# A change to a kernel

A Trainium2 kernel in Tile. Each change is traced through the code before it is run; then its result is given, and at the end why.

## The inputs

From the reference program:

~~~python
kernel_name = 'mk_adj_resnorm_d1_adj_64_67bb22'
def setup_inputs(seed: int = 0):
    np.random.seed(seed)
    _w = jnp.asarray
    def _rec_inputs():
        import jax
        import jax.numpy as jnp
        _gk = jax.random.key(seed)
        x = -0.000929 + 1 * jax.random.normal(jax.random.fold_in(_gk, 1), (8, 2048, 64), jnp.float32)
        _w = (1.0 + jnp.arange(2048, dtype=jnp.float32)) ** -0.5
        _w = _w / _w.mean()
        _pij = jnp.clip(0.00390625 * _w[:, None] * _w[None, :], 0.0, 1.0)
        _a = jax.random.uniform(jax.random.fold_in(_gk, 2), (2048, 2048)) < _pij
        adj = _a.astype(jnp.int32)
        return x, adj
    x, adj = _rec_inputs()
    def _L0_gnn_setup():
        import jax, jax.numpy as jnp
        import numpy as np
        NEG = -1e+16
        LN_EPS = 1e-05
        def _gat_layer(h, mask, b):
            scores = jnp.einsum('...nd,...md->...nm', h, h)
            scores = jnp.where(mask, scores, NEG)
            attn = jax.nn.softmax(scores, axis=-1)
            return jnp.einsum('...nm,...md->...nd', attn, h) + b
        key = jax.random.key(seed)
        ks = jax.random.split(key, 6)
        B, N, C, H, D = (8, 2048, 64, 4, 64)
        x = jax.random.normal(ks[0], (B, N, C), dtype=jnp.float32)
        graph = jax.random.randint(ks[1], (N, N), 0, 2, dtype=jnp.int32)
        bnd_h = float(np.sqrt(6.0 / (C + D)))
        Wh = jax.random.uniform(ks[2], (H, D, C), jnp.float32, -bnd_h, bnd_h)
        bh = jnp.zeros((H, D), jnp.float32)
        bnd_o = float(np.sqrt(6.0 / (H * D + D)))
        Wo = jax.random.uniform(ks[3], (D, H * D), jnp.float32, -bnd_o, bnd_o)
        bo = jnp.zeros((D,), jnp.float32)
        gamma = jnp.ones((D,), jnp.float32)
        beta = jnp.zeros((D,), jnp.float32)
        return {'x': x, 'graph': graph, 'Wh': Wh, 'bh': bh, 'Wo': Wo, 'bo': bo, 'gamma': gamma, 'beta': beta}
    _L0_gnn_all = _L0_gnn_setup()
    _L0_gnn_in = {k: v for k, v in _L0_gnn_all.items() if k in ('Wh', 'bh', 'Wo', 'bo', 'gamma', 'beta', )}
    del _L0_gnn_all
    return {
        "x": x,
        "adj": adj,
        "L0_gnn_Wh": _L0_gnn_in["Wh"],
        "L0_gnn_bh": _L0_gnn_in["bh"],
        "L0_gnn_Wo": _L0_gnn_in["Wo"],
        "L0_gnn_bo": _L0_gnn_in["bo"],
        "L0_gnn_gamma": _L0_gnn_in["gamma"],
        "L0_gnn_beta": _L0_gnn_in["beta"],
    }
~~~

## The kernel

This version passes the check below. Parts that the changes do not touch are left out, as marked.

~~~python
from contextlib import ExitStack
import math
import concourse.bass as bass
import concourse.tile as tile
from concourse import mybir
from concourse.masks import make_identity
from concourse._compat import with_exitstack
F32 = mybir.dt.float32
I32 = mybir.dt.int32
BF16 = mybir.dt.bfloat16
U8 = mybir.dt.uint8
U16 = mybir.dt.uint16
AF = mybir.ActivationFunctionType
OP = mybir.AluOpType
# ... lines 15 to 19 left out
HUB = 56
SET = 12
# ... lines 22 to 26 left out
def general_kernel(ctx: ExitStack, tc: tile.TileContext, x, adj, Wh, bh, Wo, bo, gamma, beta, out):
    nc = tc.nc
    B, N, C = x.shape
    H, D, _ = Wh.shape
    P = 128
    NB = N // P
    GI = 2
    GR = GI * P
    NG = NB // GI
    HP = H // 2
    HALF = N // 2
    const = ctx.enter_context(tc.tile_pool(name="const", bufs=1))
    big = ctx.enter_context(tc.tile_pool(name="big", bufs=1))
    epool = ctx.enter_context(tc.tile_pool(name="epool", bufs=4 * GI))
    work = ctx.enter_context(tc.tile_pool(name="work", bufs=1))
    small = ctx.enter_context(tc.tile_pool(name="small", bufs=8))
    psum = ctx.enter_context(tc.tile_pool(name="psum", bufs=2, space=bass.MemoryType.PSUM))
    def slot(dtype, name):
        return epool.tile([P, N], dtype, tag="e", name=name)
# ... lines 46 to 48 left out
    def evacuate(dst, src):
        turn[0] += 1
        if turn[0] % 2:
            nc.scalar.copy(dst, src)
        else:
            nc.vector.tensor_copy(dst, src)
# ... lines 55 to 65 left out
    def load_x(bp):
        st = slot(F32, f"x{bp}").rearrange("p (c b d) -> p c b d", b=2, d=C)
        for b2 in range(2):
            nc.sync.dma_start(out=st[:, :, b2, :], in_=x[2 * bp + b2].rearrange("(c p) d -> p c d", p=P))
        return st
    def transpose_x(bp, st):
        xT[bp] = big.tile([P, N], F32, tag="xT", name=f"xT{bp}", bufs=2)
        for c in range(N // 512):
            p = bank(f"px{bp}_{c}")
# ... lines 75 to 78 left out
    x0 = load_x(0)
# ... lines 80 to 97 left out
    hNs = [big.tile([P, NB, 3, D], F32, name=f"hN{k}") for k in range(2)]
    h2N = big.tile([P, NB, 3, D], F32, name="h2N")
    h2T = big.tile([P, N], F32, name="h2T")
# ... lines 101 to 103 left out
    def load_mask(r):
        st = slot(I32, f"adj{r}")
        nc.sync.dma_start(out=st, in_=adj[r * P:(r + 1) * P, :])
        diag = st[:, r * P:(r + 1) * P]
        nc.vector.tensor_tensor(diag, diag, ident, OP.add)
        bias[r] = const.tile([P, N], BF16, name=f"bias{r}")
        nc.gpsimd.tensor_scalar(bias[r], st, 0.0, NEG, OP.is_le, OP.mult)
    class Unit:
# ... lines 112 to 115 left out
        def prepare(self):
# ... lines 117 to 121 left out
            n, rows = self.n, slice(self.b2 * C, (self.b2 + 1) * C)
            w = whT[rows, self.hp * P:(self.hp + 1) * P]
            xt = xT[self.bp]
            self.hT = big.tile([P, N], F32, tag="hT", name=f"hT{n}")
            for c in range(N // 512):
                p = bank(f"ph{n}_{c}")
# ... lines 128 to 130 left out
            for c in range(NB // 4):
                p = bank(f"pn{n}_{c}")
# ... lines 133 to 139 left out
        def scores(self, g, step):
# ... lines 141 to 143 left out
            if half == 0:
                if r not in bias:
                    load_mask(r)
                for j in range(2):
                    self.E[g, i, j] = (slot(F32, f"e{n}_{g}_{i}_{j}"),
                                       small.tile([P, 2], F32, tag="mx", name=f"mx{n}_{g}_{i}_{j}"))
            ps = [psum.tile([P, HALF], F32, tag="s", name=f"s{n}_{g}_{step}_{j}") for j in range(2)]
            for c in range(HALF // 512):
                for j in range(2):
                    rows = slice(j * D, (j + 1) * D)
# ... lines 154 to 156 left out
            cols = slice(half * HALF, (half + 1) * HALF)
            for j in range(2):
                e, mx = self.E[g, i, j]
                nc.vector.tensor_tensor_reduce(
                    out=e[:, cols], in0=ps[j], in1=bias[r][:, cols], scale=-1.0,
                    scalar=mx[:, 0:1] if half else FMAX, op0=OP.add, op1=OP.min,
# ... lines 163 to 165 left out
        def values(self, g, between):
            n = self.n
            O = [psum.tile([P, GR], F32, tag=f"o{j}", name=f"o{n}_{g}_{j}", bufs=1) for j in range(2)]
            def turned(m):
                p = bank(f"pt{n}_{g}_{m}")
# ... lines 171 to 174 left out
                t = work.tile([P, 512], F32, tag="et", name=f"et{n}_{g}_{m}", bufs=2)
                if m % 8 in (1, 4, 7):
                    nc.vector.tensor_copy(t, p)
                else:
                    nc.scalar.copy(t, p)
                return t
            t = None
            for m in range(NB):
# ... lines 183 to 186 left out
                ahead = turned(m + 1) if m + 1 < NB else None
                for j in range(2):
                    nc.tensor.matmul(O[j], self.hN[:, m, j:j + 2, :].rearrange("p a d -> p (a d)"),
                                     t[:, j * GR:(j + 1) * GR], start=(m == 0), stop=(m == NB - 1))
# ... lines 191 to 194 left out
            lo, hi = slice(0, D), slice(D, 2 * D)
            rz = work.tile([P, GR], F32, tag="rz", name=f"rz{n}_{g}")
            z = work.tile([P, GR], F32, tag="z", name=f"z{n}_{g}")
# ... lines 198 to 202 left out
            nc.vector.tensor_scalar(z, z, b, None, OP.add)
            nc.vector.scalar_tensor_tensor(z, z, SLOPE, z, OP.mult, OP.max)
            return lambda: self.finish(g, z) if self.second else self.project(g, z)
        def project(self, g, z):
            p = bank(f"pp{self.n}_{g}")
            w = woT[:, self.hp, :]
            rows = slice(self.b2 * D, (self.b2 + 1) * D)
# ... lines 210 to 222 left out
        def finish(self, g, z):
            n, K = self.n, 2 * GI
            p = bank(f"pf{n}_{g}")
# ... lines 226 to 230 left out
            y = work.tile([P, K, D], F32, tag="y", name=f"y{n}_{g}", bufs=2)
            def norm(src, tag):
                st = small.tile([P, 4, K], F32, tag="st", name=f"st{n}_{g}_{tag}", bufs=2)
                sq = work.tile([P, K, D], F32, tag="rz", name=f"sq{n}_{g}_{tag}")
                nc.vector.tensor_reduce(st[:, 0, :], src, AX.X, OP.add)
                nc.vector.tensor_scalar(st[:, 0, :], st[:, 0, :], 1.0 / D, None, OP.mult)
                nc.vector.tensor_tensor(y, src, st[:, 0, :].unsqueeze(2).to_broadcast([P, K, D]), OP.subtract)
                nc.vector.tensor_mul(sq, y, y)
                nc.vector.tensor_reduce(st[:, 1, :], sq, AX.X, OP.add)
                nc.vector.tensor_scalar(st[:, 2, :], st[:, 1, :], 1.0 / D, EPS, OP.mult, OP.add)
# ... lines 241 to 258 left out
    todo = [(u, g) for u in units for g in range(NG)]
    started = False
    rest = None
    xst = None
    for k, (u, g) in enumerate(todo):
        if not started:
            if rest is not None:
                rest()
                rest = None
# ... lines 268 to 271 left out
        v, gv = todo[k + 1] if k + 1 < len(todo) else (None, 0)
# ... lines 273 to 275 left out
        if u.second and u.bp + 1 < B // 2:
            if g == NG - 5:
                xst = load_x(u.bp + 1)
            if g == NG - 3:
                transpose_x(u.bp + 1, xst)
        def between(s):
            nonlocal rest
            if started:
                v.scores(gv, s)
            if s == 1 and rest is not None:
                rest()
                rest = None
        rest = u.values(g, between)
    rest()
@with_exitstack
def fast_kernel(ctx: ExitStack, tc: tile.TileContext, x, adj, Wh, bh, Wo, bo, gamma, beta, out, flag):
    nc = tc.nc
    B, N, C = x.shape
    H, D, _ = Wh.shape
    P = 128
    NB = N // P
    Q = B // 2
    HP = H // 2
    K1 = D + 1
    PW = 2 * K1
    ROW = Q * PW
    PO = 2 * (D + 1)
    NS = (N - HUB) // SET
    NG = NS // 2
    M = SET * H
    GM = 2 * Q * SET
    SEG, KEEP = 8, 32
    FIRST = 60
    NR = (NS + FIRST - 1) // FIRST
    S10 = 10
    HALFN = N // 2
    NHB = (NS + S10 - 1) // S10
    assert NS * SET == N - HUB and NG * 2 == NS and HUB % 4 == 0 and NS % 2 == 0
    const = ctx.enter_context(tc.tile_pool(name="const", bufs=1))
# ... lines 315 to 321 stand in the diff
    def two(name, tag="s", **kw):
        return psum.tile([P, 2, 512], F32, tag=tag, name=name, **kw)
    def half(k):
        return slice(k * 64, (k + 1) * 64)
    def rows_tile(name):
        return rowp.tile([P, Q, PW], F32, tag="rows", name=name)
    def sums(p):
        return slice(p * K1, (p + 1) * K1)
    nc.scalar.preload_act_table_set("natural_log_exp_and_others")
    ident = const.tile([P, P], F32, name="ident")
    make_identity(nc, ident)
    identb = const.tile([P, P], BF16, name="identb")
    nc.vector.tensor_copy(identb, ident)
    share = [const.tile([P, n], F32, name=f"share{k}") for k, n in enumerate([HALFN, HALFN, HALFN, 512, 512, 2 * 456])]
    wnat = share[3][:, :H * C].rearrange("p (h c) -> p h c", h=H)
    whT = early.tile([P, H * D], F32, name="whT")
    gram = early.tile([P, H, P], F32, name="gram")
    wos = share[3][:D, H * C:H * C + H * D]
    woT = early.tile([P, HP, D], F32, name="woT")
    bhp = early.tile([P, HP], F32, name="bhp")
    bob = early.tile([P, 2, D], F32, name="bob")
    gam = const.tile([P, D], F32, name="gam")
    bet = const.tile([P, D], F32, name="bet")
    table1 = dram.tile([N, ROW], F32, name="table1")
    table2 = dram.tile([N, ROW], F32, name="table2")
    NV = (NS + 7) // 8
    rall = const.tile([P, NG + 2, 8], F32, name="rall")
    rall2 = const.tile([P, NV + 1, 8], F32, name="rall2")
    xT = early.tile([P, Q, N], F32, name="xT")
    own = const.tile([P, Q, NS * SET], F32, name="own")
    ownh = const.tile([P, 2, 2 * HUB], F32, name="ownh")
    keysi = const.tile([P, NS], I32, name="keysi")
    index = const.tile([P, NS], I32, name="index")
    mask = const.tile([P, NS, M], U8, name="mask")
    maskh = const.tile([P, NB, HUB * H], U8, name="maskh")
    maskt = const.tile([P, NHB, HUB], U8, name="maskt")
    es = [early.tile([P, 912], F32, name=f"e{k}") for k in range(2)]
    rowts = [early.tile([P, PW], F32, name=f"rowt{k}") for k in range(4)]
    over = const.tile([P, 12], F32, name="over")
    shifts = const.tile([P, 3], F32, name="shifts")
# ... lines 362 to 378 stand in the diff
        nc.sync.dma_start(out=hubraw[k], in_=adj[0:HUB, k * NCH:(k + 1) * NCH])
    for r in range(2):
        nc.sync.dma_start(out=wnat[half(r)], in_=Wh.rearrange("h d c -> d h c"))
    nc.sync.dma_start(out=wos, in_=Wo)
    load_x(1)
    with nc.allow_non_contiguous_dma(reason="a few hundred bytes of parameters"):
        nc.gpsimd.dma_start(out=bhp, in_=bh.rearrange("(q e) d -> (e d) q", e=2))
    for k in range(2):
        nc.gpsimd.dma_start(out=bob[:, k, :], in_=bo.partition_broadcast(P))
    nc.gpsimd.dma_start(out=gam, in_=gamma.partition_broadcast(P))
    nc.gpsimd.dma_start(out=bet, in_=beta.partition_broadcast(P))
    nc.gpsimd.memset(shifts[:, 0:1], -SHIFT1)
# ... lines 391 to 404 stand in the diff
            for r in range(2):
                w = wnat[half(r), h, :]
                nc.tensor.matmul(pw[half(r), r, h * D:(h + 1) * D], w, w, start=True, stop=True)
                nc.tensor.matmul(pw[half(r), r, (H + h) * D:(H + h + 1) * D], w, ident[half(r), half(r)],
                                 start=True, stop=True)
        for r in range(2):
            nc.vector.tensor_copy(gram[half(r), :, half(r)], pw[half(r), r, :H * D].rearrange("c (h e) -> c h e", h=H))
            nc.scalar.copy(whT[half(r), :], pw[half(r), r, H * D:])
        po = two("po")
        for hp in range(HP):
            nc.tensor.matmul(po[:, 0, hp * D:(hp + 1) * D], wos[:, hp * P:(hp + 1) * P], ident[:D, :D], start=True, stop=True)
# ... lines 416 to 419 left out
    def leaky(cat, n, name):
        z = work.tile([P, HP, 2, n], F32, tag="z", name=name, bufs=3)
        for hp in range(HP):
            nc.scalar.activation(z[:, hp], cat[:, :, hp * n:(hp + 1) * n], AF.Identity, bias=bhp[:, hp:hp + 1], scale=1.0)
        return z
    def leak(z):
        f = z.rearrange("p q s n -> p (q s n)")
        nc.vector.scalar_tensor_tensor(f, f, SLOPE, f, OP.mult, OP.max)
    def project(ot, cat, n):
        for hp in range(HP):
            for s in range(2):
                for j in range(2):
                    h = 2 * hp + j
                    nc.tensor.matmul(cat[half(j), s, hp * n:(hp + 1) * n], whT[half(s), h * D:(h + 1) * D],
                                     ot[half(s), h, :], start=True, stop=True)
    spare = own.bitcast(BF16).rearrange("p q n -> p (q n)")
    hubm = spare[:HUB, :N]
    hubs = spare[:HUB, N:N + NS * SET]
# ... lines 438 to 443 left out
    def hub_mask():
        pm = two("pm")
        for m in range(NB):
            nc.tensor.matmul(pm[:, m // 8, (m % 8) * HUB:(m % 8 + 1) * HUB], hubm[:, m * P:(m + 1) * P],
                             identb[:HUB, :HUB], start=True, stop=True)
        for k in range(2):
            nc.vector.tensor_scalar(
                maskh[:, k * 8:(k + 1) * 8, :].rearrange("p m (n h) -> p (m n) h", h=H),
                pm[:, k, :8 * HUB].unsqueeze(2).to_broadcast([P, 8 * HUB, H]), 0.0, 255.0, OP.is_equal, OP.mult)
    def hub_sets(b):
        return b * S10, min(S10, NS - b * S10)
    def hub_by_sets(c):
        k = slice(c * SET // 4, (c + 1) * SET // 4)
        nc.scalar.copy(hubs.rearrange("n (s k) -> n s k", k=SET)[:, :, k],
                       hubm[:, HUB:].rearrange("n (k s) -> n s k", s=NS)[:, :, k])
    def hub_mask_sets():
        pm = two("pms")
# ... lines 461 to 465 left out
        for b0, n in ((0, 9), (9, NHB - 10), (NHB - 1, 1)):
            np_ = hub_sets(b0)[1] * SET
            nc.vector.tensor_scalar(maskt[:np_, b0:b0 + n, :].rearrange("p b n -> p (b n)"),
                                    pm[:np_, b0 // 9, b0 % 9 * HUB:(b0 % 9 + n) * HUB], 0.0, 255.0, OP.is_equal, OP.mult)
    yh = share[5][:, :4 * HUB * H].rearrange("p (t n) -> p t n", t=2)
    def hub_columns():
        py = two("pyh")
# ... lines 473 to 478 left out
    def turn_x(i):
        tp = two(f"px{i}")
        turn(tp[:, 0, :], xrow[i])
        nc.scalar.copy(xT[:, :, i * P:(i + 1) * P], tp[:, 0, :].rearrange("c (q n) -> c q n", q=Q))
    def hub_scores(i, t):
        sp = two(f"sh{i}_{t}")
# ... lines 485 to 495 left out
    hubo = [two(f"oh{t}", "o") for t in range(2)]
    def hub_values(i, t):
        for v in range(2):
            for k in range(2):
                for p in range(2):
                    for u in range(2):
                        c0 = (2 * p + k) * HW + (2 * v + u) * HV
                        nc.tensor.matmul(hubo[t][half(u), v, k * PO + p * K1:k * PO + (p + 1) * K1], es[t][:, c0:c0 + 64],
                                         xrow[i][:, 2 * t + k, sums(p)], start=(i == 0 and k == 0 and p == 0),
                                         stop=(i == NB - 1), skip_group_check=True)
    def hub_end(t):
        op = hubo[t][:, :, :2 * PO].rearrange("a v (k c) -> a v k c", k=2)
        r = rall[:, NG + t, :].rearrange("a (v k p) -> a v k p", v=2, k=2)
        osb = keys[0][:, t * 512:(t + 1) * 512].rearrange("p (v k c) -> p v k c", v=2, k=2)
        nc.vector.reciprocal(r, op[:, :, :, 0:PO:PO - 1])
        nc.vector.tensor_tensor(osb.rearrange("a v k (p c) -> a v k p c", p=2),
                                op[:, :, :, 1:1 + 2 * D].rearrange("a v k (p c) -> a v k p c", p=2),
                                r.unsqueeze(4).to_broadcast([P, 2, 2, 2, D]), OP.mult)
        hub_osb[t] = osb
    def hub_later(t, new):
        n = 2 * HUB
        osb = hub_osb[t]
        def turn_back():
# ... lines 519 to 522 left out
            ot = held["oth", t] = work.tile([P, H, n], F32, tag="ot", name=f"otbh{t}")
            nc.scalar.copy(ot.rearrange("c h (w n) -> c h w n", w=8),
                           pt.rearrange("c (w n) -> c w n", w=8)[:, :, :HV].rearrange("c w (n h) -> c h w n", h=H))
        def through_heads():
            cat = new(f"cath{t}", "C")
            project(held.pop(("oth", t)), cat, n)
            z = held["zh", t] = leaky(cat, n, f"zh{t}")
            leak(z)
        def to_table():
            z = held.pop(("zh", t))
# ... lines 533 to 540 left out
            nc.vector.tensor_tensor(r[:n, 1:1 + P], ph[:n, 1, :P], bob[:n].rearrange("n p d -> n (p d)"), OP.add)
            dst = table2[:HUB, :].rearrange("n (q c) -> q n c", q=Q)
            for k in range(2):
                nc.sync.dma_start(out=dst[2 * t + k], in_=r[k * HUB:(k + 1) * HUB])
        return [turn_back, through_heads, to_table]
    hub_osb = {}
    keys = share[:2]
    cand = share[4][:, :SEG * KEEP]
    best = share[4][:, SEG * KEEP:SEG * KEEP + P]
    ahead = {}
    byset = adj[HUB:, :].rearrange("(k s) m -> k s m", s=NS)
    def load_adj(r, t, m):
# ... lines 553 to 555 left out
        raw = early.tile([120, NCH], I32, tag="raw", name=f"raw{r}_{t}_{m}", bufs=3)
        nc.sync.dma_start(out=raw[:np_], in_=byset[:, s0:s0 + ns, m * NCH:(m + 1) * NCH])
        if m == 0:
            ahead[r, t] = early.tile([120, 2, HALFN + 80], BF16, tag="a", name=f"a{r}_{t}", bufs=5)
# ... lines 560 to 563 left out
        if m == 1:
            c0 = (HUB + s0) // 2
            for h in range(2):
                d = a[:np_, h, c0:c0 + NS // 2 * SET].rearrange("p (k c) -> p k c", k=SET)[:, :, :ns // 2]
                nc.gpsimd.affine_select(out=d, in_=d, pattern=[[-ns, SET], [-2, ns // 2]], base=-h,
                                        channel_multiplier=1, compare_op=OP.not_equal, fill=1.0)
    def powers_of(ns, g):
        return powers[:ns * SET, g * 32:(g + 1) * 32] if ns == S10 else powers6[:ns * SET, g, :]
    last = NS % S10
    powers6 = early.tile([120, 3, 32], BF16, name="powers6")
    if last:
        nc.gpsimd.memset(powers6, 0.0)
    def make_powers6():
        g = in_round[NR - 1] // S10 % 3
# ... lines 578 to 589 stand in the diff
        pk = new(f"pk{r}_{t3}")
        for h in range(2):
            c = (2 * t3 + h) * 32
# ... lines 593 to 602 stand in the diff
        todo = []
        if r == 0:
            nc.gpsimd.memset(cand, 0.0)
        def top(src, dst, last):
            def job():
                nc.vector.max(out=dst, in_=src)
                if not last:
                    nc.vector.match_replace(out=src, in_to_replace=dst, in_values=src, imm_value=-1.0)
            return job
        for j in range(ns):
            for i in range(KEEP // 8):
                k = j * KEEP + i * 8
                todo.append(top(kv[:, j, :], cand[:, k:k + 8], i == KEEP // 8 - 1))
# ... lines 616 to 619 left out
        todo.append(merge)
        for i in range(P // 8):
            todo.append(top(cand, best[:, i * 8:(i + 1) * 8], i == P // 8 - 1))
# ... lines 623 to 625 left out
        def slots():
            nc.vector.tensor_copy(over[:, 2 * r + 1:2 * r + 2], best[:, P - 1:P])
            pb = two(f"pb{r}")[:, 0, :] if r == 0 else bank[0]
# ... lines 629 to 631 left out
            t = work.tile([P, 14, SET], I32, tag="member", name=f"spare{r}").rearrange("p s k -> p (s k)")
            nc.vector.tensor_scalar(index[:, s0:s0 + n_r], keysi[:, s0:s0 + n_r], N - 1, None, OP.bitwise_and)
            nc.vector.tensor_scalar(t[:, :n_r], keysi[:, s0:s0 + n_r], float(N), float(N), OP.is_lt, OP.mult)
            nc.vector.tensor_tensor(index[:, s0:s0 + n_r], index[:, s0:s0 + n_r], t[:, :n_r], OP.add)
        slots.turns = True
        todo.append(slots)
        def members(a, b):
            def job():
                w = b - a
                t = work.tile([P, 14, SET], I32, tag="member", name=f"member{a}")
                nc.vector.tensor_tensor(t[:, :w], keysi[:, a:b].unsqueeze(2).to_broadcast([P, w, SET]),
                                        bits.unsqueeze(1).to_broadcast([P, w, SET]), OP.bitwise_and)
                nc.vector.tensor_scalar(mask[:, a:b, :].rearrange("p s (k h) -> p (s k) h", h=H),
                                        t[:, :w].rearrange("p s k -> p (s k)").unsqueeze(2).to_broadcast([P, w * SET, H]),
                                        0.0, 255.0, OP.is_equal, OP.mult)
# ... lines 647 to 652 stand in the diff
    LEAD = 9
    RING = 4 * LEAD
    def gather(table, s, layer, new):
        t = rows[layer, s] = new(f"g{layer}_{s}")
        bound = {} if layer == 2 and s < RING else dict(bounds_check=N - 1, oob_is_err=False)
        nc.gpsimd.indirect_dma_start(out=t.rearrange("n q c -> n (q c)"), out_offset=None, in_=table,
                                     in_offset=bass.IndirectOffsetOnAxis(ap=index[:, s:s + 1], axis=0), **bound)
    def own_rows(m):
        w = min(4, NS - 4 * m)
        t = held["x", m] = work.tile([P, 2 * GM], F32, tag="xo", name=f"xo{m}", bufs=2)
        src = xT[:, :, HUB:].rearrange("c q (k s) -> c s q k", s=NS)[:, 4 * m:4 * m + w]
        nc.gpsimd.tensor_copy(t[:, :w * 48].rearrange("c (s q k) -> c s q k", s=w, q=Q), src)
    def columns(g, cat):
        n = min(4, NS - 4 * (g // 2)) * 48
        for k in range(2):
            nc.tensor.matmul(cat[:, k, 2 * GM:2 * GM + n], gram[:, g % 2 * 2 + k, :], held["x", g // 2][:, :n], start=True, stop=True)
    def keep_columns(g, cat):
        n = min(4, NS - 4 * (g // 2)) * 48
        if g % 2 == 0:
            held["y", g // 2] = work.tile([P, 2 * GM, H], F32, tag="yg", name=f"y{g // 2}", bufs=2)
        nc.scalar.copy(held["y", g // 2][:, :n, g % 2 * 2:g % 2 * 2 + 2], cat[:, :, 2 * GM:2 * GM + n].rearrange("p a n -> p n a"))
    def scores(g, sp):
        xt = held.pop(("T", 1, g)).rearrange("c j (q n) -> c j q n", q=Q)
# ... lines 676 to 692 left out
    def values(g, op):
        e = es[g % 2]
        rw = [rows.pop((1, 2 * g + j)) for j in range(2)]
# ... lines 696 to 701 left out
    def invert(g, op):
        v = op.rearrange("a j (k c) -> a (j k) c", k=2)[:, :, :2 * (D + 2)].rearrange("a w (s c) -> a w s c", s=2)
        osb = held["o", g] = work.tile([P, 4, 2, D], F32, tag="osb", name=f"osb{g}")
# ... lines 705 to 707 left out
        nc.vector.tensor_tensor(osb, v[:, :, :, 1:K1], r.unsqueeze(3).to_broadcast([P, 4, 2, D]), OP.mult)
    def turned(op):
        return op.rearrange("a j (k c) -> a (j k) c", k=2)[:, :, 2 * (D + 2):2 * (D + 2) + 112]
    def turn_values(g, op):
        osb = held.pop(("o", g))
        for w in range(4):
            nc.tensor.transpose(turned(op)[:, w, :], osb[:112, w].rearrange("a s c -> a (s c)"), ident[:112, :112])
    def keep_values(g, op):
        ot = held["ot", g] = work.tile([P, H, GM], F32, tag="ot", name=f"otb{g}")
        v = turned(op)
        for p in range(2):
            nc.scalar.copy(ot.rearrange("c h (p w n) -> c p h w n", p=2, w=4)[:, p],
                           v[:, :, p * 64:p * 64 + M].rearrange("c w (n h) -> c h w n", h=H))
    def second_maps(g, ph):
        z = held.pop(("z", g))
        for hp in range(HP):
            for p in range(2):
                src = z[:, hp, :, p * 48:(p + 1) * 48].rearrange("k s (w n) -> k s w n", w=4)
                dst = ph[half(p), :].rearrange("k (w s n) -> k s w n", w=4, s=2)
                nc.tensor.matmul(dst, woT[:, hp, :], src, start=(hp == 0), stop=(hp == HP - 1))
    def keep_own(g, ph):
        t = held["own", g] = work.tile([P, GM], F32, tag="own", name=f"own{g}")
# ... lines 730 to 732 left out
    def second_rows(g, pr):
        nc.tensor.transpose(pr, held.pop(("own", g)), ident)
    def keep_rows(g, pr):
        r = rowts[g % 4]
        nc.vector.tensor_tensor(r[:GM, 1:1 + P], pr, bob[:GM].rearrange("n p d -> n (p d)"), OP.add)
        dst = table2[HUB:, :].rearrange("(n s) (q c) -> s q n c", s=NS, q=Q)
        for j in range(2):
            (nc.scalar if j and g >= NG - 2 else nc.sync).dma_start(out=dst[2 * g + j], in_=r[j * 48:(j + 1) * 48])
    xbs = [early.tile([P, 8, D], F32, name=f"xb{k}") for k in range(2)]
    table3 = dram.tile([NV + 1, P, 8 * D], F32, name="table3")
    def nodes(t, v):
        s0 = 8 * v
        b0 = 2 * (t % 2) + t // 2
        def part(ap, a):
# ... lines 747 to 749 left out
        return part
# ... lines 751 to 756 left out
        for k in range(4):
            for a in range(2):
                src, w = nodes(k, v)(x, a)
                p0 = k * 32 + a * SET
                nc.sync.dma_start(out=t[p0:p0 + SET].rearrange("p (f w) c -> p f (w c)", f=2)[:, :, :w * D], in_=src)
    def add_beta(v):
        t = xbs[v % 2]
        nc.gpsimd.tensor_tensor(t, t, bet.unsqueeze(1).to_broadcast([P, 8, D]), OP.add)
        nc.sync.dma_start(out=table3[v], in_=t.rearrange("p b d -> p (b d)"))
    todo = {}
    def more(n):
# ... lines 768 to 775 stand in the diff
    hub_mask()
    hub_columns()
    load_x(2)
    load_x(3)
    picks = []
    def some(n):
        for _ in range(n):
            if picks:
                picks.pop(0)()
    def turns():
        return bool(picks) and getattr(picks[0], "turns", False)
# ... lines 787 to 797 stand in the diff
            nc.gpsimd.memset(over, 0.0)
            for k in range(SET):
                nc.gpsimd.memset(bits[:, k:k + 1], N << k)
            nc.gpsimd.memset(shifts[:, 2:3], EPS)
            nc.gpsimd.memset(ones, 1.0)
            for t in rowts + xbs:
                nc.gpsimd.memset(t, 1.0)
            if last:
                make_powers6()
        for t in range(2):
            hub_scores(i, t)
            if t == 0 and i + 1 < NB:
                turn_x(i + 1)
# ... lines 811 to 836 stand in the diff
        nc.vector.memset(e[:, 768:784], 1.0)
    begin.close()
    psumk = ctx.enter_context(tc.tile_pool(name="psumk", bufs=1, space=bass.MemoryType.PSUM))
    bank = [psumk.tile([P, 512], F32, name=f"bank{k}") for k in range(2)]
    begin = ExitStack()
    psum1 = begin.enter_context(tc.tile_pool(name="psum1", reuse_waits="tile", bufs=1, space=bass.MemoryType.PSUM))
    def one(name, tag):
        return psum1.tile([P, 2, 512], F32, tag=tag, name=name)
    def late_two(name):
        return one(name, "S")
    NU = (NS + 3) // 4
    sets = [list(range(4 * u, min(4 * u + 4, NS))) for u in range(NU)]
    bd = [t.rearrange("p (k q n) -> p k q n", k=4, q=Q) for t in (share[2][:, :512], share[2][:, 512:], share[4])]
    es2 = [t.rearrange("p (b k n) -> p b k n", b=2 * Q, k=4) for t in share[:2]]
    esh = [share[5][:, k * 456:(k + 1) * 456] for k in range(2)]
    ownb = share[3][:, :Q * 2 * HUB].rearrange("c (q p n) -> c q p n", q=Q, p=2)
    linked = maskh[:, 1:10, :].rearrange("p m n -> p (m n)")[:, :NS * SET].rearrange("p (s k) -> p s k", k=SET)
    def spread_own(u):
        w = len(sets[u])
        for p in range(2):
            src = own[half(p), :, sets[u][0] * SET:(sets[u][0] + w) * SET]
            nc.scalar.copy(bd[u % 3][half(p), :w, :, 16 * p:16 * p + SET], src.rearrange("c q (k n) -> c k q n", k=w))
# ... lines 859 to 866 left out
    def link():
        nc.vector.tensor_scalar(index[:, :RING], index[:, :RING], N - 1, None, OP.bitwise_and)
# ... lines 869 to 879 left out
    def hub_scores2(k, sp):
# ... lines 881 to 883 left out
        for q in range(Q):
            if b == NHB:
                keys = ownh[:, q // 2, q % 2 * HUB:(q % 2 + 1) * HUB]
            else:
                keys = own[:, q, b * S10 * SET:b * S10 * SET + n]
            nc.tensor.matmul(sp[:n, q * 2 * HUB:(q + 1) * 2 * HUB], keys, ownb[:, q, :, :].rearrange("c p n -> c (p n)"),
                             start=True, stop=True)
    def hub_lift2(k):
        b = hub_order[k]
        n = HUB if b == NHB else hub_sets(b)[1] * SET
        sp = held.pop(("sh", k))
# ... lines 895 to 900 left out
    def hub_values2(k):
# ... lines 902 to 905 left out
        rw = rows.pop(("h", k))
        for q in range(Q):
            for p in range(2):
                c0 = (2 * q + p) * HUB
                nc.tensor.matmul(oh2[half(p), q * W2 + p:q * W2 + p + K1], e[:n, c0:c0 + 64], rw[:n, q, sums(p)],
                                 start=(first and q == 0), stop=last, skip_group_check=True)
    def hub_step(k, sp):
        if k <= NHB:
            hub_scores2(k, sp)
            hub_lift2(k)
        if 0 < k <= NHB + 1:
# ... lines 917 to 927 stand in the diff
            weigh(i + 1, sp)
        if i >= 1 and slow and len(slow) % 3:
            slow.pop(0)()
        cat = one(f"cat{i}", "C") if i <= NG else None
        if i < NG:
            ph, pr = cat[:, 0, 384:384 + GM], cat[:GM, 1, 384:512]
        else:
            cat = one(f"cat{i}", "S" if i == NG + 1 else "C")
            ph, pr = cat[:, 0, :GM], cat[:GM, 1, :P]
        if 0 <= i - 1 < NG:
            project(held.pop(("ot", i - 1)), cat, GM)
            held["z", i - 1] = leaky(cat, GM, f"z{i - 1}")
        if 0 <= i + 2 < NG:
            t = held["T", 1, i + 2] = work.tile([P, 2, 512], F32, tag="xTg", name=f"xTg{i + 2}", bufs=3)
            for k in range(2):
                nc.scalar.copy(t[:, k, :], bank[k])
        if 0 <= i + 1 < NG:
            lift(i + 1)
        if 0 <= i < NG:
# ... lines 947 to 949 left out
        if 0 <= i + LOOK < NG and i > -3:
            for j in range(2):
                gather(table1, 2 * (i + LOOK) + j, 1, rows_tile)
        if NG - LOOK <= i < NG - 1:
            for j in range(2):
                k = 2 * (i - NG + LOOK) + j
                hub_block(k, rows_tile(f"gh{k}"))
        if i + 6 < NG and i % 2 == 0 and i >= -2:
            own_rows((i + 6) // 2)
        if i >= 60 and i % 2 == 0 and ahead_of_second:
            ahead_of_second.pop(0)()
        if 0 <= (i - 30) // 2 <= NV:
            (add_beta if i % 2 else load_own)((i - 30) // 2)
        if 0 <= i - 1 < NG:
            leak(held["z", i - 1])
        if i >= 0:
            if turns():
                some(1)
            if slow and len(slow) % 3 == 0:
                slow.pop(0)()
            more(1)
            if todo3 and i == todo3[0][0]:
                make_keys(2, todo3.pop(0)[1], late_two)
            if not picks:
                ready = done
            if not picks and not todo3 and done < NS:
                picks = pick(2)
                done = NS
            assert i + 1 + LOOK >= NG or 2 * (i + 1 + LOOK) + 1 < ready
        if 0 <= i - 2 < NG:
# ... lines 980 to 986 stand in the diff
        if 0 <= i - 3 < NG:
            keep_rows(i - 3, pr)
# ... lines 989 to 995 stand in the diff
        if 0 <= i < NG:
            turn_values(i, op)
            keep_values(i, op)
        if 0 <= i + 3 < NG:
            turn(bank[1], rows[1, 2 * (i + 3) + 1])
        if NG - 3 <= i < NG:
            hub_step(i - NG + 3, bank[0])
    for k in range(3, 9):
        hub_step(k, one(f"sh{k}", "OSC"[k % 3])[:, 0, :])
    assert not picks and not pieces and not todo3 and done == NS and not ahead_of_second
    begin.close()
    stage.close()
    late = ctx.enter_context(tc.tile_pool(name="late", reuse_waits="tile", bufs=2))
    psum2 = ctx.enter_context(tc.tile_pool(name="psum2", reuse_waits="tile", bufs=1, space=bass.MemoryType.PSUM))
    def bank2(name, tag, bufs=1):
        return psum2.tile([P, 2, 512], F32, tag=tag, name=name, bufs=bufs)
    xts = [late.tile([P, 2, 512], F32, name=f"xts{k}", bufs=1) for k in range(4)]
    hrows = [late.tile([P, Q, PW], F32, name=f"hrows{k}", bufs=1) for k in range(6)]
    rowt2 = [late.tile([P, Q, PW], F32, name=f"rows2_{k}", bufs=1) for k in range(RING)]
# ... lines 1015 to 1028 left out
    def scores2(u):
        w = len(sets[u])
        sp = bank[0].rearrange("p (k n) -> p k n", k=4)
        for k, s in enumerate(sets[u]):
            xt = held["T", 2, s // 2].rearrange("c j (q n) -> c j q n", q=Q)
            for q in range(Q):
                nc.tensor.matmul(sp[q * 32:(q + 1) * 32, k, :], bd[u % 3][:, k, q, :], xt[:, s % 2, q, :], start=True, stop=True,
                                 tile_position=(0, q * 32))
        e = held["E", u] = late.tile([P, 4, P], F32, tag="eT", name=f"eT{u}", bufs=2)
        nc.scalar.activation(e[:, :w], sp[:, :w], AF.Exp, bias=shifts[:, 1:2], scale=1.0)
    def turn_scores(u):
        w = len(sets[u])
        e = held.pop(("E", u))
# ... lines 1042 to 1045 left out
    def keep_scores(u, a):
        w = len(sets[u])
        te = held.pop(("te", u))
        on = linked[:, sets[u][0]:sets[u][0] + w, :]
        nc.vector.tensor_tensor(es2[a][:, :, :w, a * SET:(a + 1) * SET], te.rearrange("p k (b n) -> p b k n", n=16)[:, :, :w, :SET],
                                on.unsqueeze(1).to_broadcast([P, 2 * Q, w, SET]), OP.mult)
    def values2(op, sets, e, a, more):
        for k, s in enumerate(sets):
            rw = rows.pop((2, s))
            for f in range(2):
                for t in range(4):
                    q, p = 2 * f + t % 2, t // 2
                    nc.tensor.matmul(op[t * 32:(t + 1) * 32, f, k * W2 + p:k * W2 + p + K1], e[:, 2 * q + p, k, :],
                                     rw[:, q, sums(p)], start=(a == 0 and k == 0), stop=(k >= more), skip_group_check=True,
                                     tile_position=(0, t * 32))
    batches = {}
    def norm(name, v, i, vals, dens, nb, store):
# ... lines 1063 to 1067 left out
        row = lambda t: t.unsqueeze(1).to_broadcast([P, nb, D])
# ... lines 1069 to 1071 left out
        def first():
# ... lines 1073 to 1076 left out
            nc.vector.tensor_tensor(y if len(vals.shape) < 4 else y.rearrange("p (f w) d -> p f w d", f=2), vals,
                                    col(r) if len(vals.shape) < 4 else
                                    r.rearrange("p (f w) -> p f w", f=2).unsqueeze(3).to_broadcast([P, 2, nb // 2, D]), OP.mult)
        def act():
            nc.vector.scalar_tensor_tensor(flat(y), flat(y), SLOPE, flat(y), OP.mult, OP.max)
        def mean(k):
            def job():
                nc.vector.tensor_reduce(st[:, k, :], y, AX.X, OP.add)
            return job
        def centre(k):
            def job():
                nc.vector.scalar_tensor_tensor(y, col(st[:, k, :]), -1.0 / D, y, OP.mult, OP.add)
                sqs[k] = late.tile([P, 8, D], F32, tag="sq", name=f"sq{k}_{name}", bufs=4)[:, :nb]
                nc.scalar.square(flat(sqs[k]), flat(y))
            return job
        def var(k):
            def job():
                if at[k] not in batches:
                    batches[at[k]] = late.tile([P, 2, 8], F32, tag="var", name=f"var{at[k]}", bufs=6), []
                t, used = batches[at[k]]
                used.append((k, nb))
                nc.vector.tensor_reduce(t[:, k, :nb], sqs.pop(k), AX.X, OP.add)
            return job
        def scale(k):
            nc.vector.tensor_tensor(y, y, col(batches[at[k]][0][:, k, :nb]), OP.mult)
        def again():
            scale(0)
            nc.vector.tensor_tensor(y, y, row(gam), OP.mult)
            nc.vector.tensor_tensor(y, y, xr[:, :nb], OP.add)
# ... lines 1106 to 1118 left out
    def norm_sets(v, op):
        def store(y):
            for t in range(4):
                for a in range(2):
                    dst, w = nodes(t, v)(out, a)
                    p0 = t * 32 + a * SET
                    queue = nc.sync if v < NV - 1 else (nc.sync, nc.scalar, nc.gpsimd)[(2 * t + a) % 3]
                    queue.dma_start(out=dst, in_=y[p0:p0 + SET].rearrange("p (f w) c -> p f (w c)", f=2)[:, :, :w * D])
# ... lines 1127 to 1135 left out
    def spread(u, parts):
        for k, part in enumerate(parts):
            for t in range(2):
                at = jobs.setdefault((u + k, t), [])
                if k == 0:
                    at[:0] = part[t]
                else:
                    at.extend(part[t])
    def work_on(u, t):
        for job in jobs.pop((u, t), ()):
            job()
    def turn2(u, part):
        for s in part:
# ... lines 1149 to 1152 left out
            nc.scalar.copy(xts[s // 2 % 4][:, s % 2, :], tp)
    tot = late.tile([P, 8], F32, name="tot", bufs=1)
    def range_of(k, r):
        f = r.rearrange("p g k -> p (g k)")
        nc.vector.tensor_reduce(tot[:, 2 * k:2 * k + 1], f, AX.X, OP.add)
# ... lines 1158 to 1160 left out
    def lists_fit():
        nc.vector.tensor_reduce(tot[:, 4:5], over, AX.X, OP.max)
        nc.vector.tensor_scalar(tot[:, 4:5], tot[:, 4:5], float(N), None, OP.is_lt)
    def in_limits():
# ... lines 1165 to 1167 left out
        fl = late.tile([1, 1], I32, name="fl", bufs=1)
# ... lines 1169 to 1171 left out
    for u in range(-3, NU + 5):
# ... lines 1173 to 1189 left out
        for _ in range(2 if u == -3 else 1):
# ... lines 1191 to 1213 left out
    assert not jobs
def gat_kernel(tc: tile.TileContext, x, adj, Wh, bh, Wo, bo, gamma, beta, out):
    nc = tc.nc
    with tc.tile_pool(name="flags", bufs=1, space=bass.MemoryType.DRAM) as pool:
        flag = pool.tile([1, 1], I32, name="flag")
# ... lines 1219 to 1245 left out
~~~

## The check

Each version is built for the chip and then run in the instruction-level simulator with its race detector on. The run must end, and the outputs must be finite and agree with the reference within bounds. A version can fail by a data race, a semaphore race, a deadlock, NaN or inf, wrong values, a read of memory that it has not written, or a refusal by the build. The simulator fills memory that was never written with NaN and refuses most reads of bytes that still belong to an earlier tile. Tile gives a tile its slot at its first write; tiles of one tag take their slots in the order in which the code first writes them, while other ready work may be reordered; a deadlock over slots is found when the kernel is built.

## Change 1, to the kernel above

~~~diff
--- before.py
+++ after.py
@@ -315,7 +315,8 @@
     dram = ctx.enter_context(tc.tile_pool(name="scratch", bufs=1, space=bass.MemoryType.DRAM))
     stage = ExitStack()
     early = stage.enter_context(tc.tile_pool(name="early", bufs=1))
-    rowp = stage.enter_context(tc.tile_pool(name="rowp", bufs=10))
+    ROWS = 10
+    rowp = stage.enter_context(tc.tile_pool(name="rowp", bufs=ROWS))
     work = stage.enter_context(tc.tile_pool(name="work", bufs=2))
     begin = ExitStack()
     psum = begin.enter_context(tc.tile_pool(name="psum", bufs=2, space=bass.MemoryType.PSUM))
@@ -362,17 +363,21 @@
     ones = const.tile([P, 1], F32, name="ones")
     bits = const.tile([P, SET], I32, name="bits")
     xrow = {}
-    def load_x(i):
+    def start_x(i):
         t = xrow[i] = rows_tile(f"x{i}")
         nc.vector.memset(t[:, :, 0:PW:PW - 1], 1.0)
+    def load_x(i):
+        t = xrow[i]
         for p in range(2):
-            nc.scalar.dma_start(out=t[:, :, 1 + p * D:1 + (p + 1) * D],
+            nc.sync.dma_start(out=t[:, :, 1 + p * D:1 + (p + 1) * D],
                                 in_=x[p::2, i * P:(i + 1) * P, :].rearrange("q n c -> n q c"))
     def save_x(i):
         nc.sync.dma_start(out=table1[i * P:(i + 1) * P, :], in_=xrow[i].rearrange("n q c -> n (q c)"))
     NCH = HALFN
     in_round = [min(FIRST, NS - FIRST * r) for r in range(NR)]
     pieces = [(r, t, m) for r in range(NR) for t in range((in_round[r] + S10 - 1) // S10) for m in range(2)]
+    for i in range(ROWS):
+        start_x(i)
     load_x(0)
     hubraw = [early.tile([HUB, NCH], I32, tag="raw", name=f"hubraw{k}", bufs=3) for k in range(2)]
     for k in range(2):
@@ -391,14 +396,24 @@
     nc.gpsimd.memset(shifts[:, 1:2], -SHIFT2)
     nc.gpsimd.memset(gram, 0.0)
     powers = early.tile([120, P], BF16, name="powers")
-    number = share[2].bitcast(U16).rearrange("p (h c) -> p h c", h=2)
+    number = share[2].bitcast(BF16).rearrange("p (h c) -> p h c", h=2)
+    adds = early.tile([64, 32], BF16, name="adds")
     def make_powers():
         nc.gpsimd.memset(powers, 0.0)
         d = powers[:, :126].rearrange("p (g c) -> p g c", g=3)[:, :, :10]
         for k in range(SET):
             nc.gpsimd.affine_select(out=d, in_=d, pattern=[[0, 3], [-1, 10]], base=-10 * k, channel_multiplier=1,
-                                    compare_op=OP.not_equal, fill=float(1 << k))
-        nc.gpsimd.iota(number, [[1, 2], [2, SEG // 2], [SEG, HALFN // (SEG // 2)]], base=0, channel_multiplier=0)
+                                    compare_op=OP.not_equal, fill=float(N << k))
+        n = HALFN // (SEG // 2)
+        count = work.tile([P, 2, 512], F32, tag="xTg", name="count", bufs=3).rearrange("p a b -> p (a b)").bitcast(I32)
+        nc.gpsimd.memset(adds, 0.0)
+        nc.gpsimd.memset(number[:64], 0.0)
+        for row, steps in ((0, (0, SEG, 0)), (32, (1, 0, 2))):
+            nc.gpsimd.memset(adds[row:row + 1], 1.0)
+            for h in range(2):
+                part = count[row:row + 1]
+                nc.gpsimd.iota(part, [[steps[1], n], [steps[2], SEG // 2]], base=h * steps[0], channel_multiplier=0)
+                nc.gpsimd.tensor_copy(number[row:row + 1, h, :], part)
     def weights():
         pw = two("pw")
         for h in range(H):
@@ -578,12 +593,10 @@
         d = powers6[:last * SET, g, 10 * g:10 * g + last]
         for k in range(SET):
             nc.gpsimd.affine_select(out=d, in_=d, pattern=[[-1, last]], base=-last * k, channel_multiplier=1,
-                                    compare_op=OP.not_equal, fill=float(1 << k))
-    def keep_keys(dst, pk, part, h):
+                                    compare_op=OP.not_equal, fill=float(N << k))
+    def keep_keys(dst, pk):
         w = HALFN // (SEG // 2)
-        nc.vector.scalar_tensor_tensor(dst.rearrange("p (j q) -> p j q", q=w),
-                                       pk.rearrange("p b c -> p (b c)").rearrange("p (q j) -> p j q", q=w),
-                                       float(N), number[part, h, :].rearrange("p (j q) -> p j q", q=w), OP.mult, OP.add)
+        nc.scalar.copy(dst.rearrange("p (j q) -> p j q", q=w), pk.rearrange("p b c -> p (b c)").rearrange("p (q j) -> p j q", q=w))
     def make_keys(r, t3, new):
         n = in_round[r]
         groups = [(t, min(S10, n - S10 * t)) for t in range(3 * t3, min(3 * t3 + 3, (n + S10 - 1) // S10))]
@@ -593,10 +606,11 @@
             for b in range(2):
                 for i, (t, ns) in enumerate(groups):
                     nc.tensor.matmul(pk[c:c + 32, b, :], powers_of(ns, t % 3), ahead[r, t][:ns * SET, h, b * 512:(b + 1) * 512],
-                                     start=(i == 0), stop=(i == len(groups) - 1), tile_position=(0, c))
-        for h in range(2):
-            part = slice((2 * t3 + h) * 32, (2 * t3 + h + 1) * 32)
-            keep_keys(keys[r % 2][part, :], pk[part], part, h)
+                                     start=(i == 0), stop=False, tile_position=(0, c))
+                nc.tensor.matmul(pk[c:c + 32, b, :], adds[:33], number[:33, h, b * 512:(b + 1) * 512],
+                                 start=False, stop=True, tile_position=(0, c))
+        part = slice(2 * t3 * 32, (2 * t3 + 2) * 32)
+        keep_keys(keys[r % 2][part, :], pk[part])
     def pick(r):
         kv = keys[r % 2].rearrange("p (j q) -> p j q", j=SEG // 2)
         ns = SEG // 2
@@ -647,6 +661,7 @@
             return job
         for a in range(s0, s0 + n_r, 14):
             todo.append(members(a, min(a + 14, s0 + n_r)))
+            todo[-1].later = a >= 14
         return todo
     rows = {}
     held = {}
@@ -768,8 +783,8 @@
         for _ in range(n):
             if pieces:
                 load_adj(*pieces.pop(0))
+    make_powers()
     more(2)
-    make_powers()
     hub_links()
     weights()
     turn_x(0)
@@ -787,11 +802,17 @@
     for e in es:
         nc.vector.memset(e[:, 4 * HW:], 1.0)
     pend = None
+    saved = 0
     for i in range(NB):
+        if ROWS <= i + 4 < NB:
+            start_x(i + 4)
         if i + 4 < NB:
             load_x(i + 4)
-        save_x(i)
-        more(2 if i < 7 else 1)
+        more(2 if i < 10 else 1)
+        for _ in range(0 if i < 3 else 1 if i < 8 else 2):
+            if saved <= i:
+                save_x(saved)
+                saved += 1
         if i == 6:
             nc.gpsimd.memset(rall[:, NG:, :], 1.0)
             nc.gpsimd.memset(rall2, 1.0)
@@ -811,26 +832,33 @@
             if pend:
                 hub_values(*pend)
             pend = i, t
-            if t == 1 and i in (3, 6):
-                make_keys(0, (i - 3) // 3, two)
-                if i == 6:
+            if t == 1 and i in (3, 7):
+                make_keys(0, (i - 3) // 4, two)
+                if i == 7:
                     picks = pick(0)
-            if t == 1 and i in (9, 15):
-                make_keys(1, (i - 9) // 6, two)
-            if t == 0 and 10 <= i < 14:
-                hub_by_sets(i - 10)
-            if t == 0 and i == 14:
+            if t == 1 and i in (11, 14):
+                make_keys(1, (i - 11) // 3, two)
+            if t == 0 and 9 <= i < 13:
+                hub_by_sets(i - 9)
+            if t == 0 and i == 13:
                 hub_mask_sets()
             some(3)
+    own_rows(0)
+    own_rows(1)
+    for g in range(2):
+        cat = two(f"cat_{g}")
+        columns(g, cat)
+        keep_columns(g, cat)
     hub_values(*pend)
-    while picks:
-        picks.pop(0)()
+    assert saved == NB
+    rest = [job for job in picks if getattr(job, "later", False)]
+    for job in picks:
+        if job not in rest:
+            job()
     LOOK = 5
     for g in range(LOOK - 2):
         for j in range(2):
             gather(table1, 2 * g + j, 1, rows_tile)
-    own_rows(0)
-    own_rows(1)
     for t in range(2):
         hub_end(t)
     for e in es:
@@ -917,11 +945,11 @@
             hub_values2(k - 1)
     ahead_of_second = ([clear_own] + [lambda t=t: nc.vector.memset(t, 0.0) for t in bd + es2] + [clear_ends, link] +
                        [lambda u=u: spread_own(u) for u in range(3)])
-    picks = pick(1)
+    picks = rest + pick(1)
     ready, done = FIRST, 2 * FIRST
     todo3 = [(10, 0), (14, 1)]
     slow = hub_later(0, one) + hub_later(1, one)
-    for i in range(-4, NG + 3):
+    for i in range(-3, NG + 3):
         if 0 <= i + 1 < NG:
             sp = one(f"s{i + 1}", "S")
             scores(i + 1, sp)
@@ -980,7 +1008,7 @@
             second_maps(i - 2, ph)
         if 0 <= i - 3 < NG:
             second_rows(i - 3, pr)
-        if 0 <= i + 4 < NG + NG % 2:
+        if 2 <= i + 4 < NG + NG % 2:
             columns(i + 4, cat)
         if 0 <= i - 2 < NG:
             keep_own(i - 2, ph)
@@ -989,7 +1017,7 @@
         for _ in range((2 if i < 22 or i % 2 else 1) if i >= 0 else 0):
             if not turns():
                 some(1)
-        if 0 <= i + 4 < NG + NG % 2:
+        if 2 <= i + 4 < NG + NG % 2:
             keep_columns(i + 4, cat)
         if 0 <= i + 3 < NG:
             turn(bank[0], rows[1, 2 * (i + 3)])
~~~

### Trace

**Step 1, inventory.**
- `ROWS = 10`: same slot count for `rowp`.
- `start_x`/`load_x`: the memset and the loads are split; loads move from the scalar to the sync queue; ten row tiles start early.
- `number` becomes BF16 in `share[2]`; new `adds` [64, 32] BF16; `count` takes tag "xTg".
- `powers`/`powers6` fills become `N << k`.
- `keep_keys` becomes a ScalarE copy; each key group gains a K=33 matmul.
- `later` is set on `members` jobs; `rest` is prepended to `pick(1)`.
- `make_powers` is issued before `more(2)`.
- Loop: `start_x(i + 4)`, delayed `save_x`, more pieces, moved `make_keys`/`hub_by_sets`/`hub_mask_sets`.

**Step 2, row slots.** Tiles x0..x9 fill ten slots. At i=6 `start_x(10)` needs x0 gone. Does its save come earlier? The save count is 0 for i<3, one for i=3..7, then up to two: x0 at i=3, x1 at 4, x2 at 5, x3 at 6, x4 at 7, x5 and x6 at 8, x7 and x8 at 9, x9 and x10 at 10, x11 at 11, then one each to x15 at i=15. `start_x(11)` at i=7 needs x1, `start_x(14)` at i=10 needs x4, `start_x(15)` at i=11 needs x5. Each save precedes its start, and `hub_values` for those rows lies several trips back. `saved == NB` holds. On the sync queue, `load_x(10)` waits for a memset that waits only for earlier issued saves and other accesses of the old tile, so no cycle forms.

**Step 3, row contents.** The memset writes columns 0 and 129 (`0:PW:PW-1`, PW=130); the loads write 1..64 and 65..128. All 130 are written before `save_x`. Every index used by `load_x` has a started tile: 0..9 up front, 10..15 just before. Gathers 0..5 take the slots of x6..x11, whose saves are issued by i=11; they read `table1`, a tracked DRAM tile, after all sixteen saves.

**Step 4, key numbers.** Did the old layout hold h+2j+8q at (j q), with pk column q*4+j? Yes. The new row 0 iota is `[[8,256],[0,4]]`, giving 8q; row 32 is `[[0,256],[2,4]]` with base h, giving 2j+h. Their sum at column 4q+j is 8q+2j+h. In BF16, 2040 = 255*8 needs eight significant bits, so it is exact; 0..7 are exact. The fills 2^11..2^22 are powers of two. The largest key is 2^23-2^11+2047, below 2^24, so the fp32 sum is exact. The old value, code*2048+number, is the same.

**Step 5, operands of the added matmul.** `adds[:33]` is [33, 32] and `number[:33, h, ...]` is [33, 512]. Rows 1..31 of both are zeroed by `memset(adds, 0.0)` and `memset(number[:64], 0.0)`; rows 0 and 32 are then written. No NaN row enters. `share[2]` gives 4096 bytes, or 2x1024 BF16. GpSimd writes only partitions 0 and 32 of `count` and reads those same ones back. Its size matches the "xTg" tile and it dies at once.

**Step 6, PSUM accumulation.** Per (h, b) the first group matmul has `start`, the added one `start=False, stop=True`. Output is quadrant c, bank b, so the `has_written` bits cleared by one group belong to no other open group. Could two row tiles write one bank together? The Trainium skill's PSUM page warns of different row tiles there; K=120 and K=33 both begin at row 0 and overlap, so they are not disjoint row tiles. Whether the builder takes a 33-row operand with `tile_position=(0, c)` is not printed; 0 and c are multiples of 32.

**Step 7, evacuation.** `part` is 64*t3..64*t3+63, both quadrants of this t3. ScalarE reads PSUM fp32 and writes SBUF fp32. The rearrangement is (q j) to (j q), as before. Quadrants outside `part` are not read. Columns 30 and 31 of powers are zero, so those rows hold the plain number as before.

**Step 8, lifetime of `number`.** Last reads are `make_keys(2, ...)` at i=10 and 14 of the late loop. `bd` memsets over `share[2]` are popped only at `i >= 60`.

**Step 9, "a" slots, five.** Pieces issued by trip i are 2+2(i+1) for i below 10, then one more per trip. At i=3 there are 10, five tiles, then `make_keys(0,0)` frees three. At i=7 there are 18, so the ninth tile is wanted while (0,3), (0,4), (0,5), (1,0), (1,1) live. Its release comes from `make_keys(0,1)`, later in the same trip. Is this a cycle? That call reads (0,3..5), already loaded, and a PSUM "s" tile whose predecessors depend on rows and xT, not on piece (1,2). Work on the other engines may go ahead, so the write simply waits. The same occurs at i=10: the twelfth tile waits for `make_keys(1,0)` at i=11, which needs only (1,0..2). "raw" slots stall meanwhile, but nothing in either call needs the stalled pieces. Later: 28 pieces after i=15, the last six at late i=0..5, five "a" tiles in round 2. `make_keys(2,0)` at 10 and `(2,1)` at 14 have them.

**Step 10, picks.** Round 0 has about 39 printed jobs. Three run at i=7, six per trip from 8, so they finish near i=13 and `rest` is empty. Even with four left over, pick(1) would end at late i=21 and the assertion bites first at i=24. Pick(2), 38 jobs, ends near i=46 against a bound of 53. Deferred jobs read only `keysi` and `bits`, neither overwritten for those sets. `over` and `bits` are written at i=6, before `pick(0)` at 7.

**Step 11, hub masks.** `hub_by_sets(0..3)` runs at i=9..12, `hub_mask_sets` at 13, still in that order.

**Step 12, early columns.** `own_rows` reads all of xT; the last block is written by `turn_x(15)` at i=14. `columns` writes cat columns 192..383 in each bank; `keep_columns` for g=0 and 1 fills all four heads of `y0`. The late loop now starts columns at g=2 (i=-2), using x[1]; `own_rows(2)` at i=-2 takes the slot of x[0], already consumed. Nothing else acted at i=-4.

**Step 13, an idle tile.** At i=-3 `cat-3` is named but never written, since `columns` is skipped and `project` starts at i=1. A slot is given at first write, so it holds none and nothing reads it.

**Step 14, weighing.** No fault stands. The riskiest new access is the K=33 read of `number` and `adds`, closed by the two memsets to zero. The residual doubts are the "a" tiles that wait on later code and the 33-row tile shape. The forecast is that the version is likely to pass.

Verdict before the run: it passes the check (chance of passing: 80 in 100).

### Result

The version passed the check.

## Why change 1 passed

A near version read memory that it had not written, or went out of bounds:

~~~text
RuntimeError: Attempt to read data for sbuf tensor x10_756 (id: 80) accessed memory that's potentially conflicting with
  - x0_120 (line 328, id: 41)
~~~

From that version to this one:

~~~diff
--- before.py
+++ after.py
@@ -364,8 +364,9 @@
     bits = const.tile([P, SET], I32, name="bits")
     xrow = {}
+    def start_x(i):
+        t = xrow[i] = rows_tile(f"x{i}")
+        nc.vector.memset(t[:, :, 0:PW:PW - 1], 1.0)
     def load_x(i):
-        t = xrow[i] = rows_tile(f"x{i}")
-        if i < ROWS:
-            nc.vector.memset(t[:, :, 0:PW:PW - 1], 1.0)
+        t = xrow[i]
         for p in range(2):
             nc.sync.dma_start(out=t[:, :, 1 + p * D:1 + (p + 1) * D],
@@ -376,4 +377,6 @@
     in_round = [min(FIRST, NS - FIRST * r) for r in range(NR)]
     pieces = [(r, t, m) for r in range(NR) for t in range((in_round[r] + S10 - 1) // S10) for m in range(2)]
+    for i in range(ROWS):
+        start_x(i)
     load_x(0)
     hubraw = [early.tile([HUB, NCH], I32, tag="raw", name=f"hubraw{k}", bufs=3) for k in range(2)]
@@ -802,4 +805,6 @@
     saved = 0
     for i in range(NB):
+        if ROWS <= i + 4 < NB:
+            start_x(i + 4)
         if i + 4 < NB:
             load_x(i + 4)
~~~

The easiest place to break was the pair of ones columns in recycled row tiles. `rowp` has ten slots, so `x10` to `x15` take the slots of `x0` to `x5`. The two loads in `load_x` fill columns 1..64 and 65..128 of each 130-wide row; columns 0 and 129 come only from `nc.vector.memset(t[:, :, 0:PW:PW - 1], 1.0)`.

The near version ran that memset only under `if i < ROWS:`, relying on the ones that an earlier tile left. Its message names `x10_756` read over bytes that conflict with `x0_120`. These are the first recycled tile and the former owner of its slot. The reading instruction is not named; it is likely one that takes the whole row or its ones columns. The refusal of an earlier tile's bytes is the simulator's stated rule.

Here `start_x` writes both columns for every tile: ten in `for i in range(ROWS):`, six under `if ROWS <= i + 4 < NB:`, each before its `load_x`. The slots are free in time: `start_x(10)` comes at trip 6, `save_x(0)` at trip 3; `start_x(15)` at trip 11, `save_x(5)` at trip 8.

The new key sum is sound too: both memsets zero rows 1..31 of the 33-row operands, and the largest key is 2^23 - 1, exact in fp32.

On a chip. No chip run of this version is shown, and a pass in the simulator leaves that open.

The trace in hindsight. The forecast was right. Step 3 decided it: it counts all 130 columns as written before `save_x`, which is exactly what the near version broke. Step 2's save schedule recounts correctly. One sentence of step 12 is false, without harm: `own_rows(0)` and `own_rows(1)` do not read all of `xT`. They take eight of the 166 sets, with columns up to 1889, so block 15 is not among them.

The result settles for the simulator and the build what steps 6, 9 and 14 left open: the 33-row operand with `tile_position=(0, c)` is accepted, and the "a" tiles that wait on a later `make_keys` do not deadlock. Step 9 rested on work on the other engines moving ahead, and step 10 on a job count of 39 with some lines of `pick` left out.

To carry over. When a tile's constant columns are set by a separate memset, check that the memset runs for every tile that reuses a pool slot, since values left by the slot's earlier tile do not count as written for the simulator. Then check that the earlier tile's last reader does not need that memset, or work held behind it, so that no cycle forms.
